# A change to a kernel

A Trainium2 kernel in Tile for eight cores. Each change is traced through the code before it is run; then its result is given, and at the end why.

## The inputs

From the reference program:

~~~python
kernel_name = 'mk_conv_preact_d1_conv_nchw512_r2_c320a2'
_drawn_inputs = setup_float32
def setup_float32(seed: int=0):
    np.random.seed(seed)
    _w = jnp.asarray
    def _rec_inputs():
        import jax
        import jax.numpy as jnp
        _gk = jax.random.key(0)
        x = -9.26e-05 + 0.9999 * jax.random.normal(jax.random.fold_in(_gk, 1), (32, 256, 48, 48), jnp.float32)
        return x
    x = _rec_inputs()
    def _L0_conv_setup():
        import jax, jax.numpy as jnp
        import numpy as np
        K = 3
        M = 4
        key = jax.random.key(0)
        ks = jax.random.split(key, 10)
        N, C, H, W = (32, 256, 48, 48)
        Cm = C // M
        P = 256
        sc = 0.05
        x = jax.random.normal(ks[0], (N, C, H, W), jnp.float32)
        Wc = jax.random.normal(ks[1], (Cm, C), jnp.float32) * sc
        bc = jax.random.normal(ks[2], (Cm,), jnp.float32) * sc
        Wkk = jax.random.normal(ks[3], (K * K,), jnp.float32) * sc
        bkk = jax.random.normal(ks[4], (K * K,), jnp.float32) * sc
        Wck = jax.random.normal(ks[5], (Cm, 2), jnp.float32) * sc
        bck = jax.random.normal(ks[6], (Cm,), jnp.float32) * sc
        b_ad = jax.random.normal(ks[7], (Cm,), jnp.float32) * sc
        Wf = jax.random.normal(ks[8], (P, Cm), jnp.float32) * sc
        bf = jax.random.normal(ks[9], (P,), jnp.float32) * sc
        return {'x': x, 'Wc': Wc, 'bc': bc, 'Wkk': Wkk, 'bkk': bkk, 'Wck': Wck, 'bck': bck, 'b_ad': b_ad, 'Wf': Wf, 'bf': bf}
    _L0_conv_all = _L0_conv_setup()
    _L0_conv_in = {k: v for k, v in _L0_conv_all.items() if k in ('Wc', 'bc', 'Wkk', 'bkk', 'Wck', 'bck', 'b_ad', 'Wf', 'bf')}
    del _L0_conv_all
    return {'x': x, 'L0_conv_Wc': _L0_conv_in['Wc'], 'L0_conv_bc': _L0_conv_in['bc'], 'L0_conv_Wkk': _L0_conv_in['Wkk'], 'L0_conv_bkk': _L0_conv_in['bkk'], 'L0_conv_Wck': _L0_conv_in['Wck'], 'L0_conv_bck': _L0_conv_in['bck'], 'L0_conv_b_ad': _L0_conv_in['b_ad'], 'L0_conv_Wf': _L0_conv_in['Wf'], 'L0_conv_bf': _L0_conv_in['bf']}
def setup_float32(seed=0):
    import zlib
    import numpy as np
    out = dict(_drawn_inputs(seed))
    spreads = {}
    factors = {'L0_conv_bc': 4.168,
     'L0_conv_Wkk': 64.0,
     'L0_conv_bkk': 8.0,
     'L0_conv_b_ad': 8.0,
     'L0_conv_bf': 4.329}
    for name, (base, spread) in spreads.items():
        noise = np.random.default_rng([zlib.crc32(name.encode()), seed]).standard_normal(out[name].shape)
        drawn = base * np.exp(spread * noise) if base else spread * noise
        out[name] = jnp.asarray(drawn.astype(out[name].dtype))
    for name, factor in factors.items():
        out[name] = (out[name] * factor).astype(out[name].dtype)
    return out
def setup_inputs():
    return {k: jnp.asarray(v).astype(jnp.bfloat16) for k, v in setup_float32(0).items()}
~~~

## The kernel

This version passes the check below.

~~~python
import ml_dtypes
import numpy as np
from concourse import mybir
from concourse.libnrt import (
    PhysicalAddress,
    get_dma_mask_from_physical,
    logical_to_physical_core_id,
)
BF = mybir.dt.bfloat16
F32 = mybir.dt.float32
ACT = mybir.ActivationFunctionType
ALU = mybir.AluOpType
AX = mybir.AxisListType
N_ARMS = 512
HW = 2304
W = 48
PR = 16
NP = 3
PN = PR * W
F_ROWS = [(0, 5), (5, 10), (10, 16), (16, 26), (26, 32), (32, 42), (42, 48)]
C_ROWS = [0, 10, 18, 26, 34, 42, 50]
NC = 6
ENGINES_PER_SEND = 8
def input_shard_spec():
    return {"x": (("core_a", "core_b", "hbm"), None, None, None)}
def _route(arm, rank):
    logical = arm.logical - arm.logical % 8 + rank
    phys = logical_to_physical_core_id(logical, arm.node_id_4, trn_type="TRN2")
    pa = PhysicalAddress.from_phys(phys, node_id=arm.node_id_4)
    mask = get_dma_mask_from_physical(arm.pa.phys, phys)
    if mask == 0xFFFF:
        mask = 0xFF00 if arm.logical % 8 == 3 else 0x00FF
    assert bin(mask).count("1") == ENGINES_PER_SEND
    return pa, mask
class Exchange:
    def __init__(self, tc, cc, land):
        self.tc, self.cc, self.land = tc, cc, land
        self.used = 0
        self.handed = {}
    def slot(self, p, k):
        tiles = self.land[p]
        return tiles[k % len(tiles)]
    def needs_credit(self, p, k):
        return k >= 2
    def sem(self):
        self.used += 1
        return self.cc.sems[self.used - 1]
    def step(self, k, src, peers, part, credits=(), first=False):
        cc = self.cc
        view = lambda t: t[:, :] if part is None else t[:, 2 * PN * part : 2 * PN * (part + 1)]
        arrived = {p: self.sem() for p in peers}
        for _, kk in credits:
            if kk not in self.handed:
                self.handed[kk] = self.sem()
        for arm in self.tc.SwitchCoreId([mybir.EngineType.Pool], n=N_ARMS):
            r = arm.logical % 8
            if r == 0:
                if first:
                    cc.wait_entry_barrier(synchronizes=[t[:] for ts in self.land.values() for t in ts])
                for q, kk in credits:
                    pa, mask = _route(arm, q)
                    cc.remote_sem_update(
                        self.handed[kk],
                        pid=pa.pnc,
                        routing_id=pa.rid,
                        dma_engine_mask=mask,
                        release=[self.slot(q, kk)[:]],
                    )
                for p in peers:
                    cc.wait_inc(arrived[p], ENGINES_PER_SEND, acquire=[view(self.slot(p, k))])
            elif r in peers:
                pa, mask = _route(arm, 0)
                if self.needs_credit(r, k) and not part:
                    cc.wait_inc(self.handed[k], ENGINES_PER_SEND, block_collective=True)
                cc.remote_dma(
                    view(self.slot(r, k)),
                    view(src),
                    remote_sem=arrived[r],
                    pid=pa.pnc,
                    routing_id=pa.rid,
                    dma_engine_mask=mask,
                )
def kernel(tc, ins, outs):
    with tc.manual_schedule():
        _kernel(tc, ins, outs)
def _kernel(tc, ins, outs):
    nc = tc.nc
    x, out = ins["x"], outs[0]
    xv = x.rearrange("n (p g) h w -> n p g (h w)", g=2)
    ov = out.rearrange("n (p g) h w -> n p g (h w)", g=2)
    ident_c = nc.inline_tensor(np.eye(128, dtype=ml_dtypes.bfloat16), name="c_ident")
    group_c = nc.inline_tensor(
        np.kron(np.eye(32), np.full((4, 4), 1.0 / (8 * HW))).astype(np.float32), name="c_group"
    )
    ones10_c = nc.inline_tensor(np.array([[1.0] * 10 + [0.0]], dtype=ml_dtypes.bfloat16), name="c_ones10")
    floor_c = nc.inline_tensor(np.array([[0.0]] * 10 + [[1.0]], dtype=np.float32), name="c_floor")
    with (
        tc.sbuf_pool(name="const", bufs=1) as cp,
        tc.sbuf_pool(name="landing", bufs=1) as lp,
        tc.sbuf_pool(name="work", bufs=2) as wp,
        tc.psum_pool(name="ps_f", bufs=2) as pf,
        tc.psum_pool(name="ps_y", bufs=2) as py,
        tc.psum_pool(name="ps_o", bufs=2) as po,
        tc.psum_pool(name="ps_s", bufs=2) as ps,
    ):
        xt = [cp.tile([128, 2 * HW], BF, name=f"xt{k}") for k in range(4)]
        def pieces(t):
            return t[:, :].rearrange("p (j g n) -> p j g n", j=NP, g=2)
        def load(k):
            for j in range(NP):
                nc.sync.dma_start(out=pieces(xt[k])[:, j, :, :], in_=xv[k][:, :, j * PN : (j + 1) * PN])
        load(0)
        col = lambda name: ins[name].rearrange("(p o) -> p o", o=1)
        row = lambda name: ins[name].rearrange("(o f) -> o f", o=1)
        ident = cp.tile([128, 128], BF, name="ident")
        group = cp.tile([128, 128], F32, name="group")
        wc = cp.tile([64, 256], BF, name="wc")
        wf = cp.tile([128, 2, 2, 64], BF, name="wf")
        bf_col = cp.tile([128, 2], BF, name="bf_col")
        wck = cp.tile([64, 2], BF, name="wck")
        cols = cp.tile([64, 2], BF, name="cols")
        brow = cp.tile([1, 128], BF, name="brow")
        ones10 = cp.tile([1, 11], BF, name="ones10")
        floor = cp.tile([11, 1], F32, name="floor")
        sel = cp.tile([11, 9], BF, name="sel")
        wsel = cp.tile([64, 2, 11], BF, name="wsel")
        nc.scalar.dma_start(out=ident[:], in_=ident_c[:, :])
        warm = cp.tile([1, 1], F32, name="warm")
        nc.vector.memset(warm[:], 0.0)
        nc.scalar.activation(warm[:], warm[:], ACT.Sqrt)
        nc.scalar.dma_start(out=wc[:], in_=ins["L0_conv_Wc"][:, :])
        nc.scalar.dma_start(out=group[:], in_=group_c[:, :])
        for d in range(2):
            nc.sync.dma_start(out=wf[:, :, d, :], in_=ins["L0_conv_Wf"].rearrange("(p g) c -> p g c", g=2))
        nc.sync.dma_start(out=bf_col[:], in_=ins["L0_conv_bf"].rearrange("(p g) -> p g", g=2))
        nc.gpsimd.dma_start(out=wck[:], in_=ins["L0_conv_Wck"][:, :])
        nc.gpsimd.dma_start(out=cols[:, 1:2], in_=col("L0_conv_bck"))
        nc.gpsimd.dma_start(out=sel[0:9, :], in_=ident_c[0:9, 0:9])
        nc.gpsimd.dma_start(out=sel[9:10, :], in_=row("L0_conv_Wkk"))
        nc.gpsimd.dma_start(out=sel[10:11, :], in_=row("L0_conv_bkk"))
        nc.gpsimd.memset(wsel[:], 0.0)
        nc.gpsimd.tensor_copy(wsel[:, 0, 0:9], wck[:, 1:2].to_broadcast([64, 9]))
        nc.gpsimd.tensor_copy(wsel[:, 0, 9:11], wck[:, 0:1].to_broadcast([64, 2]))
        nc.gpsimd.tensor_copy(wsel[:, 1, 10:11], cols[:, 1:2])
        nc.gpsimd.dma_start(out=brow[:, 0:64], in_=row("L0_conv_bc"))
        nc.gpsimd.dma_start(out=brow[:, 64:128], in_=row("L0_conv_bc"))
        nc.gpsimd.dma_start(out=ones10[:], in_=ones10_c[:, :])
        nc.gpsimd.dma_start(out=floor[:], in_=floor_c[:, :])
        nc.gpsimd.dma_start(out=cols[:, 0:1], in_=col("L0_conv_b_ad"))
        dummy = cp.tile([128, 512], BF, name="dummy")
        nc.vector.memset(dummy[:], 0.0)
        one = cp.tile([1, 1], BF, name="one")
        nc.vector.memset(one[:], 1.0)
        eps = cp.tile([128, 1], F32, name="eps")
        nc.vector.memset(eps[:], 1e-5)
        fpad = [cp.tile([128, 50, 50], BF, name=f"fpad{i}") for i in range(2)]
        wds = [cp.tile([128, 3, 128], BF, name=f"wd{i}") for i in range(2)]
        vvs = [cp.tile([128, 2, 11], BF, name=f"vv{i}") for i in range(2)]
        mvs = [cp.tile([128, 4, 2], F32, name=f"mv{i}") for i in range(2)]
        for t in fpad:
            nc.vector.memset(t[0:64, 0:50:49, :], 0.0)
            nc.vector.memset(t[64:128, 48:50, :], 0.0)
            nc.vector.memset(t[:, :, 0:50:49], 0.0)
        for t in wds:
            nc.vector.memset(t[64:128, :, 64:128], 0.0)
        for t in vvs:
            nc.vector.memset(t[:, :, 10:11], 0.0)
        for t in mvs:
            nc.vector.memset(t[:], 0.0)
        def warm_pe(n):
            pt = py.tile([128, 512], F32, name="py")
            for _ in range(n):
                nc.tensor.matmul(pt[:, 0:480], lhsT=dummy[:, 0:128], rhs=dummy[:, 0:480], start=True, stop=True)
        wct = cp.tile([128, 2, 2, 64], BF, name="wct")
        wft = cp.tile([128, 2, 128], BF, name="wft")
        fbias = cp.tile([128, 2], F32, name="fbias")
        rml = cp.tile([11, 3, 2, 64], BF, name="rml")
        rmu = cp.tile([11, 3, 64], BF, name="rmu")
        def setup_in():
            pt = ps.tile([128, 2, 64], BF, name="small")
            wcv = wc[:].rearrange("o (p g) -> o g p", g=2)
            for g in range(2):
                nc.tensor.transpose(pt[:, g, :], wcv[:, g, :], ident[0:64, 0:64])
            nc.scalar.copy(wct[:], pt[:].unsqueeze(2).to_broadcast([128, 2, 2, 64]))
        def setup_dyn():
            pw = ps.tile([11, 2, 64], F32, name="small")
            for j in range(2):
                nc.tensor.matmul(pw[:, j, :], lhsT=wsel[:, j, :], rhs=ident[0:64, 0:64], start=True, stop=True)
            w01 = cp.tile([11, 2, 64], F32, name="w01")
            nc.scalar.copy(w01[:], pw[:])
            tmp = cp.tile([11, 9, 64], F32, name="rtmp")
            nc.gpsimd.tensor_tensor(
                tmp[:],
                sel[:].unsqueeze(2).to_broadcast([11, 9, 64]),
                w01[:, 0:1, :].to_broadcast([11, 9, 64]),
                op=ALU.mult,
            )
            for dst, t0 in ((rml[:, :, 0, :], 0), (rml[:, :, 1, :], 6), (rmu[:], 3)):
                nc.gpsimd.tensor_tensor(
                    dst, tmp[:, t0 : t0 + 3, :], w01[:, 1:2, :].to_broadcast([11, 3, 64]), op=ALU.add
                )
        def setup_out():
            for g in range(2):
                pt = ps.tile([128, 128], BF, name="small")
                nc.tensor.transpose(pt[:], wf[:, g, :, :].rearrange("p d c -> p (d c)"), ident[:])
                nc.scalar.copy(wft[:, g, :], pt[:])
        def setup_fbias():
            pt = ps.tile([128, 2], F32, name="small")
            for g in range(2):
                nc.tensor.matmul(pt[:, g : g + 1], lhsT=wft[0:64, g, :], rhs=cols[:, 0:1], start=True, stop=True)
            nc.vector.tensor_tensor(fbias[:], pt[:], bf_col[:], op=ALU.add)
        land = {
            p: [lp.tile([128, 2 * HW], BF, name=f"land{p}_{i}") for i in range(2)]
            for p in range(1, 8)
        }
        class Image:
            def __init__(self, k):
                self.k, self.t, self.x = k, xt[k], pieces(xt[k])
                self.fp, self.wd, self.vv, self.mv = fpad[k % 2], wds[k % 2], vvs[k % 2], mvs[k % 2]
                self.m1 = wp.tile([128, NP, 2, 384], BF, name="m1", bufs=1)
                self.mt = wp.tile([128, 6 * 336], BF, name="mt", bufs=1)
                self.mx = wp.tile([128, NP, 2, 3], F32, name="mx")
                self.pf = {}
                self.py = {}
            def stat(self, j):
                if j == 0:
                    self.ps = ps.tile([128, 2, 96], F32, name="small")
                for i in range(8):
                    nc.tensor.matmul(
                        self.ps[:], lhsT=ident[:], rhs=self.x[:, j, :, i * 96 : (i + 1) * 96], start=j + i == 0, stop=j + i == 9
                    )
                junk = wp.tile([128, 2 * PN], BF, name="junk", bufs=1)
                a = 2 * PN * j
                n = PN if self.k == 0 and j == 1 else 2 * PN
                nc.scalar.activation(junk[:, :n], self.t[:, a : a + n], ACT.Square, accum_out=self.mv[:, j, 1:2])
                nc.vector.tensor_tensor(self.m1[:, j], self.x[:, j, :, 0:384], self.x[:, j, :, 384:768], op=ALU.max)
                if n == PN:
                    xs = self.t[:, a + n : a + 2 * n]
                    nc.vector.scalar_tensor_tensor(
                        self.mt[:, 0:n], xs, 1.0, xs, op0=ALU.mult, op1=ALU.mult, accum_out=self.mv[:, 3, 1:2]
                    )
            def sums_end(self):
                if self.k == 0:
                    nc.vector.tensor_reduce(self.mv[:, 2, 0:1], self.ps[:], axis=AX.XY, op=ALU.add)
                else:
                    nc.vector.tensor_reduce(self.mv[:, 0:2, 0], self.ps[:], axis=AX.X, op=ALU.add)
            def channel_sums(self):
                if self.k:
                    return self.mv[:, 0:2, 0]
                t = wp.tile([128, 2], F32, name="csum", bufs=1)
                nc.vector.tensor_reduce(t[:], self.ps[:], axis=AX.X, op=ALU.add)
                return t[:]
            def maxima(self, steps):
                m = lambda off, n: self.mt[:, off : off + 6 * n].rearrange("p (a n) -> p a n", a=6)
                lv = [self.m1[:].rearrange("p j g n -> p (j g) n"), m(0, 192), m(6 * 192, 96), m(6 * 288, 48)]
                for i in steps:
                    if i < 3:
                        n = 192 >> i
                        nc.vector.tensor_tensor(lv[i + 1], lv[i][:, :, 0:n], lv[i][:, :, n : 2 * n], op=ALU.max)
                    else:
                        nc.vector.tensor_reduce(
                            self.mx[:].rearrange("p j g b -> p (j g b)"),
                            lv[3].rearrange("p a (b w) -> p (a b) w", w=16),
                            axis=AX.X,
                            op=ALU.max,
                        )
            def scale(self):
                pg = ps.tile([128, 2], F32, name="small")
                js = (0, 1, 3, 2) if self.k == 0 else (0, 1, 2)
                for j in js:
                    nc.tensor.matmul(pg[:], lhsT=group[:], rhs=self.mv[:, j, :], start=j == 0, stop=j == 2)
                k0 = self.k == 0
                if k0:
                    setup_out()
                    warm_pe(6)
                    self.maxima(range(1, 2))
                gm = wp.tile([128, 2], F32, name="gm")
                nvar = wp.tile([128, 1], F32, name="nvar")
                rstd = wp.tile([128, 1], F32, name="rstd")
                nm = wp.tile([128, 2], BF, name="nm")
                nc.vector.tensor_copy(gm[:], pg[:])
                nc.vector.scalar_tensor_tensor(nvar[:], gm[:, 0:1], gm[:, 0:1], gm[:, 1:2], op0=ALU.mult, op1=ALU.subtract)
                nc.vector.tensor_scalar(nvar[:], nvar[:], 0.0, -1.0, op0=ALU.min, op1=ALU.mult)
                nc.scalar.activation(rstd[:], nvar[:], ACT.Sqrt, bias=eps[:])
                nc.vector.tensor_scalar(nm[:, 0:1], gm[:, 0:1], -1.0, None, op0=ALU.mult)
                csum = self.channel_sums()
                nc.vector.scalar_tensor_tensor(nm[:, 1:2], gm[:, 0:1], -1.0, nm[:, 0:1], op0=ALU.mult, op1=ALU.subtract)
                if not k0:
                    nc.vector.tensor_scalar(self.vv[:, :, 9], csum, 1.0 / HW, gm[:, 0:1], op0=ALU.mult, op1=ALU.subtract)
                nc.vector.reciprocal(rstd[:], rstd[:])
                self.ws = wp.tile([128, 2, 128], BF, name="ws")
                nc.vector.tensor_scalar(
                    self.ws[:].rearrange("p g c -> p (g c)"), wct[:].rearrange("p g d c -> p (g d c)"), rstd[:], None, op0=ALU.mult
                )
                if k0:
                    self.maxima(range(2, 3))
                    nc.vector.tensor_scalar(self.vv[:, :, 9], csum, 1.0 / HW, gm[:, 0:1], op0=ALU.mult, op1=ALU.subtract)
                    self.maxima(range(3, 4))
                nc.vector.tensor_scalar(
                    self.vv[:, :, 0:9].rearrange("p g (j b) -> p j g b", j=NP), self.mx[:], gm[:, 0:1], None, op0=ALU.subtract
                )
                self.nm = nm
            def start(self):
                pb = ps.tile([128, 1], F32, name="small")
                pgk = ps.tile([11, 128], F32, name="small")
                nc.tensor.matmul(pb[:], lhsT=brow[:], rhs=one[:], start=True, stop=False)
                nc.tensor.matmul(pgk[:], lhsT=ones10[:], rhs=brow[:], start=True, stop=False)
                for g in range(2):
                    for j in range(2):
                        nc.tensor.matmul(pb[:], lhsT=self.ws[:, g, :], rhs=self.nm[:, j : j + 1], start=False, stop=g + j == 2)
                self.f_mm(0)
                self.f_mm(1)
                for g in range(2):
                    nc.tensor.matmul(pgk[:], lhsT=self.vv[:, g, :], rhs=self.ws[:, g, :], start=False, stop=g == 1)
                self.fb = wp.tile([128, 1], F32, name="fb")
                nc.scalar.copy(self.fb[:], pb[:])
                self.gk = wp.tile([11, 128], BF, name="gk")
                nc.vector.tensor_scalar(self.gk[:], pgk[:], floor[:], None, op0=ALU.max)
                self.f_act(0)
                self.f_act(1, vector=True)
            def dyn(self):
                pl = ps.tile([128, 3, 128], F32, name="small")
                pu = ps.tile([128, 3, 64], F32, name="small")
                nc.tensor.matmul(pl[:].rearrange("p a b -> p (a b)"), lhsT=self.gk[:], rhs=rml[:].rearrange("p a b c -> p (a b c)"), start=True, stop=True)
                nc.tensor.matmul(pu[:].rearrange("p a b -> p (a b)"), lhsT=self.gk[:], rhs=rmu[:].rearrange("p a b -> p (a b)"), start=True, stop=True)
                nc.scalar.activation(self.wd[0:64, :, :], pl[0:64], ACT.Relu)
                nc.vector.tensor_scalar(self.wd[64:128, :, 0:64], pu[64:128], 0.0, None, op0=ALU.max)
            def f_mm(self, c):
                a, b = F_ROWS[c]
                j, n = a // PR, (b - a) * W
                o = (a - j * PR) * W
                pt = pf.tile([128, 480], F32, name="pf")
                for g in range(2):
                    nc.tensor.matmul(pt[:, :n], lhsT=self.ws[:, g, :], rhs=self.x[:, j, g, o : o + n], start=g == 0, stop=g == 1)
                self.pf[c] = pt
            def f_act(self, c, vector=False):
                a, b = F_ROWS[c]
                v = self.pf[c][:, : (b - a) * W].rearrange("p (r w) -> p r w", w=W)
                for h, up in ((slice(0, 64), 1), (slice(64, 128), 0)):
                    dst = self.fp[h, a + up : b + up, 1:49]
                    if vector:
                        nc.vector.tensor_scalar(dst, v[h], self.fb[h, :], 0.0, op0=ALU.add, op1=ALU.max)
                    else:
                        nc.scalar.activation(dst, v[h], ACT.Relu, bias=self.fb[h, :])
            def conv(self, c, fill=2):
                a, b = C_ROWS[c], C_ROWS[c + 1]
                pt = py.tile([128, 512], F32, name="py")
                for _ in range(fill):
                    nc.tensor.matmul(pt[:, 0:480], lhsT=dummy[:, 0:128], rhs=dummy[:, 0:480], start=True, stop=True)
                for s in range(3):
                    nc.tensor.matmul(pt[:, : (b - a) * W], lhsT=self.wd[:, s, :], rhs=self.fp[:, a:b, s : s + W], start=s == 0, stop=s == 2)
                self.py[c] = pt
            def y_act(self, c):
                a, b = C_ROWS[c], C_ROWS[c + 1]
                if c == 0:
                    self.yc = wp.tile([128, HW], BF, name="yc", bufs=1)
                lo, hi = max(a, 2), min(b, 48)
                pt = self.py[c]
                nc.scalar.copy(self.yc[0:64, a * W : hi * W], pt[0:64, 0 : (hi - a) * W])
                nc.scalar.copy(self.yc[64:128, (lo - 2) * W : (b - 2) * W], pt[64:128, (lo - a) * W : (b - a) * W])
            def finish(self, c):
                cs = slice(c * 384, (c + 1) * 384)
                for g in range(2):
                    pt = po.tile([128, 384], F32, name="po")
                    nc.tensor.matmul(pt[:], lhsT=wft[:, g, :], rhs=self.yc[:, cs], start=True, stop=True)
                    xs = self.x[:, c // 2, g, (c % 2) * 384 : (c % 2 + 1) * 384]
                    nc.vector.scalar_tensor_tensor(xs, pt[:], fbias[:, g : g + 1], xs, op0=ALU.add, op1=ALU.add)
        with tc.collective(
            replica_groups=[list(range(8))],
            shared_outs=[t[:] for ts in land.values() for t in ts],
            sems=7 * 12 + 3,
        ) as cc:
            ex = Exchange(tc, cc, land)
            pid = nc.sync.partition_id()
            def store(n, src, j, h=None):
                a, b = (0, PN) if h is None else (h * PN // 2, (h + 1) * PN // 2)
                nc.sync.dma_start(
                    out=ov[n][:, :, j * PN + a : j * PN + b], in_=pieces(src)[:, j, :, a:b], cond=pid == 0
                )
            P = (1, 4, 2, 5, 3, 6, 7)
            def sent(k, j):
                store(k, im.t, j, 1 if k + j == 0 else None)
                credits = [(p, k) for p in (1, 4, 2, 5, 3, 6, 7) if ex.needs_credit(p, k)]
                ex.step(k, im.t, P, j, credits=credits if j == 0 else [], first=k + j == 0)
                for p in P:
                    store(4 * p + k, ex.slot(p, k), j)
            im = Image(0)
            warm_pe(6)
            im.stat(0)
            im.stat(1)
            nc.vector.memset(xt[1][0:1, 0:1], 0.0)
            load(1)
            setup_dyn()
            setup_in()
            im.stat(2)
            im.maxima(range(1))
            im.sums_end()
            load(2)
            load(3)
            im.scale()
            im.start()
            warm_pe(2)
            im.dyn()
            im.conv(0, fill=0)
            im.f_mm(2)
            for k in range(4):
                nxt = Image(k + 1) if k < 3 else None
                last = nxt is None
                d = 1 if k == 0 else 0
                for c in range(NC):
                    im.y_act(c)
                    if c == 0:
                        im.f_act(2, vector=k == 0)
                        im.f_mm(3)
                        if k == 0:
                            setup_fbias()
                        im.finish(0)
                        im.f_act(3)
                        im.conv(1)
                        if k == 0:
                            store(0, im.t, 0, 0)
                        im.f_mm(4)
                    elif c == 1:
                        im.conv(2)
                        im.finish(1)
                        im.f_act(4)
                        im.f_mm(5)
                        im.f_act(5)
                    elif c == 2:
                        im.conv(3)
                        im.finish(2)
                        im.f_mm(6)
                    elif c == 3:
                        im.conv(4)
                        im.f_act(6)
                        if not (last or d):
                            nxt.scale()
                        im.finish(3)
                    elif c == 4:
                        im.conv(5)
                        if not last:
                            nxt.start() if not d else nxt.scale()
                        im.finish(4)
                    else:
                        if not last:
                            nxt.dyn() if not d else nxt.start()
                        im.finish(5)
                        if not last:
                            if d:
                                nxt.dyn()
                            nxt.f_mm(2)
                            nxt.conv(0)
                    if not last:
                        for j in ({1: (0,), 2: (1,), 3: (2,)} if d else {0: (0,), 1: (1, 2)}).get(c, ()):
                            nxt.stat(j)
                        if c == (3 if d else 1):
                            nxt.maxima(range(0, 2))
                            nxt.sums_end()
                            nxt.maxima(range(2, 4))
                    if c % 2:
                        sent(k, c // 2)
                im = nxt
~~~

## The check

Each version is built for the chip and then run in the instruction-level simulator with its race detector on. The run must end, and the outputs must be finite and agree with the reference within bounds. A version can fail by a data race, a semaphore race, a deadlock, NaN or inf, wrong values, a read of memory that it has not written, or a refusal by the build. The simulator fills memory that was never written with NaN and refuses most reads of bytes that still belong to an earlier tile. Tile gives a tile its slot at its first write; tiles of one tag take their slots in the order in which the code first writes them, while other ready work may be reordered; a deadlock over slots is found when the kernel is built.

## Change 1, to the kernel above

~~~diff
--- before.py
+++ after.py
@@ -21,6 +21,7 @@
 C_ROWS = [0, 10, 18, 26, 34, 42, 50]
 NC = 6
 ENGINES_PER_SEND = 8
+ORDER = (1, 4, 2, 5, 3, 6, 7)
 def input_shard_spec():
     return {"x": (("core_a", "core_b", "hbm"), None, None, None)}
 def _route(arm, rank):
@@ -37,18 +38,25 @@
         self.tc, self.cc, self.land = tc, cc, land
         self.used = 0
         self.handed = {}
+        self.arrived = {}
     def slot(self, p, k):
         tiles = self.land[p]
         return tiles[k % len(tiles)]
     def needs_credit(self, p, k):
         return k >= 2
+    def groups(self, k):
+        return tuple((p,) for p in ORDER) if k == 0 else ((1, 4), (2, 5), (3, 6, 7))
     def sem(self):
         self.used += 1
         return self.cc.sems[self.used - 1]
     def step(self, k, src, peers, part, credits=(), first=False):
         cc = self.cc
         view = lambda t: t[:, :] if part is None else t[:, 2 * PN * part : 2 * PN * (part + 1)]
-        arrived = {p: self.sem() for p in peers}
+        for group in self.groups(k):
+            key = (k if k < 2 else 1, part, group)
+            if key not in self.arrived:
+                self.arrived[key] = self.sem()
+        arrived = {p: (group, self.arrived[k if k < 2 else 1, part, group]) for group in self.groups(k) for p in group}
         for _, kk in credits:
             if kk not in self.handed:
                 self.handed[kk] = self.sem()
@@ -66,8 +74,12 @@
                         dma_engine_mask=mask,
                         release=[self.slot(q, kk)[:]],
                     )
-                for p in peers:
-                    cc.wait_inc(arrived[p], ENGINES_PER_SEND, acquire=[view(self.slot(p, k))])
+                for group in self.groups(k):
+                    cc.wait_inc(
+                        arrived[group[0]][1],
+                        ENGINES_PER_SEND * len(group),
+                        acquire=[view(self.slot(p, k)) for p in group],
+                    )
             elif r in peers:
                 pa, mask = _route(arm, 0)
                 if self.needs_credit(r, k) and not part:
@@ -75,7 +87,7 @@
                 cc.remote_dma(
                     view(self.slot(r, k)),
                     view(src),
-                    remote_sem=arrived[r],
+                    remote_sem=arrived[r][1],
                     pid=pa.pnc,
                     routing_id=pa.rid,
                     dma_engine_mask=mask,
@@ -368,7 +380,7 @@
         with tc.collective(
             replica_groups=[list(range(8))],
             shared_outs=[t[:] for ts in land.values() for t in ts],
-            sems=7 * 12 + 3,
+            sems=3 * 7 + 3 * 3 + 2,
         ) as cc:
             ex = Exchange(tc, cc, land)
             pid = nc.sync.partition_id()
@@ -377,10 +389,10 @@
                 nc.sync.dma_start(
                     out=ov[n][:, :, j * PN + a : j * PN + b], in_=pieces(src)[:, j, :, a:b], cond=pid == 0
                 )
-            P = (1, 4, 2, 5, 3, 6, 7)
+            P = ORDER
             def sent(k, j):
                 store(k, im.t, j, 1 if k + j == 0 else None)
-                credits = [(p, k) for p in (1, 4, 2, 5, 3, 6, 7) if ex.needs_credit(p, k)]
+                credits = [(p, k) for p in ORDER if ex.needs_credit(p, k)]
                 ex.step(k, im.t, P, j, credits=credits if j == 0 else [], first=k + j == 0)
                 for p in P:
                     store(4 * p + k, ex.slot(p, k), j)
~~~

### Trace

1. The diff, hunk by hunk.
 - `ORDER = (1, 4, 2, 5, 3, 6, 7)` becomes a module constant.
 - `Exchange` gains the dict `self.arrived` and `groups(k)`: seven single-peer groups for k = 0, and `((1, 4), (2, 5), (3, 6, 7))` otherwise.
 - `step` takes arrival semaphores from that dict by `(k if k < 2 else 1, part, group)`, so k = 1, 2, 3 share them.
 - Rank 0 waits once per group for `ENGINES_PER_SEND * len(group)` and acquires several landing views.
 - The sender takes `arrived[r][1]` as its remote semaphore.
 - `sems` goes from 87 to `3 * 7 + 3 * 3 + 2`, which is 32.
 - `P` and the credit list use `ORDER`. No tile, PSUM bank, pool tag, or compute instruction is touched.

2. Names and shapes. `arrived[p]` is now a pair `(group, sem)`. The wait uses `arrived[group[0]][1]` and the send uses `arrived[r][1]`, so both pick the semaphore object. `elif r in peers` runs with r from 1 to 7, and each rank is in exactly one group: 1,4 / 2,5 / 3,6,7 covers seven ranks with none repeated. No key is missing, because the loop before the comprehension fills the same keys.

3. Count of semaphores. At k = 0, parts 0, 1, 2 take 7 each, so `used` goes 7, 14, 21. At k = 1 the three parts take 3 each: 24, 27, 30. At k = 2 the keys `(1, part, group)` already exist, so no arrival semaphore is taken, and `handed[2]` makes 31. At k = 3 `handed[3]` makes 32, index 31 of a list of 32. The old constant was 87 with 84 + 2 = 86 taken, so one was spare. Could the spare have been needed by `wait_entry_barrier`? Its call names no semaphore and the code only reaches `cc.sems` through `sem()`; nothing printed uses the 87th. The list fits exactly.

4. First trips, k = 0. `groups(0)` gives `(1,)`, `(4,)`, and so on, so each wait is for 8 × 1 = 8 on its own semaphore, acquiring one view. These are the counts and semaphores of the earlier code in the same order. k = 0 keys begin with 0, and k = 1 keys with 1.
 That separation matters: `needs_credit` is `k >= 2`, so a fast peer may send k = 1 while rank 0 still waits for k = 0. The two images use different semaphores and different slots (`k % 2`), so an early k = 1 increment cannot meet a k = 0 wait.

5. Middle trip, k = 1, part 0. Peer 1 sends with 8 engines into `land1_1`, peer 4 into `land4_1`, both incrementing the semaphore of `(1, 0, (1, 4))`. Rank 0 waits for 16. Can 16 be reached before both pieces land? Each piece supplies exactly 8 (`assert bin(mask).count("1") == ENGINES_PER_SEND`), so 16 needs all of both, provided that no third transfer feeds this semaphore yet. The third group is 3 × 8 = 24 for 3, 6, 7, with the same argument. Parts differ in the key, so part 1 sent early by peer 1 cannot fill part 0's count.
 The Trainium skill, on DMA, warns that two DMAs in flight sharing a semaphore can make an intermediate count pass early, and that only the full count means landed. Here the wait is on the full sum, not an intermediate.

6. The reuse: can k = 2 part 0 of peer 1 add to `(1, 0, (1, 4))` before peer 4's k = 1 piece is in? Then 8 + 8 from peer 1 alone would release rank 0 too soon. On the sender, k = 2 part 0 first executes `cc.wait_inc(self.handed[k], ENGINES_PER_SEND, block_collective=True)` on Pool.
 `handed[2]` is raised only by rank 0's `remote_sem_update` in `step(2, ..., 0)`. On rank 0's Pool that arm comes after `step(1, ..., 0)`, `step(1, ..., 1)` and `step(1, ..., 2)`, each of which ends with waits for 16, 16 and 24. So the credit leaves only once every k = 1 piece from every peer, all parts, has been counted. The wait is made by the issuing sequencer before dispatch, and the skill's DMA page says that is where semaphore waits happen, so this order does not rest on DMA completion order. The path closes for part 0.

7. Parts 1 and 2 of k = 2 have no credit wait (`and not part`). They follow part 0's credit wait in the same peer's Pool program, so they issue after it too. Their semaphores `(1, 1, ...)` and `(1, 2, ...)` were consumed by rank 0 at k = 1 before the credit. Closed by the same line.

8. Last trip, k = 3. `handed[3]` is a separate semaphore, sent at the head of `step(3, ..., 0)`, after the three k = 2 steps' waits on rank 0. The peer's k = 3 increments therefore follow rank 0's k = 2 waits. One group semaphore for (1, 4) thus sees 16, then 16, then 16 increments: a running 48, each batch separated by a wait and a credit. For (3, 6, 7) it is 24, 48, 72.

9. How does `wait_inc` treat a semaphore used before? If it tested an absolute value, the k = 2 wait for 16 would pass at once on the leftover 16 and stores would read stale slots. The printed name and argument state an increment, and the passing code calls it with 8 for each transfer; the lines of `wait_inc` are left out. A running target or a subtraction both work: a subtraction after the wait precedes the credit on the same queue, so no next-image increment can collide with it. The arms of `SwitchCoreId` do not add: one core executes one arm per step. This is the remaining uncertainty.

10. Landing memory. k = 2 writes `land*_0`, last read by k = 0 stores. The credit keeps `release=[self.slot(q, kk)[:]]`, the whole tile, so those stores still gate it. k = 3 does the same for `land*_1`. The acquire list for a group has views of 2 or 3 distinct tiles, all of the same part, and the stores `store(4 * p + k, ex.slot(p, k), j)` come after. Every view in `P` is acquired by one of the groups, so no store reads an unacquired slot. Passing a list of several views has a form already present in `synchronizes=[...]`.

11. Could the grouping deadlock? Rank 0 at k = 1 waits for peers that need no credit. At k = 2 it issues all seven credits before any group wait, since the credit loop stands above the wait loop. A peer's send depends on its own compute and on that credit. The credits need stores of k − 2, which need the earlier acquisitions only. There is no cycle; a group wait only delays peer 1's store until peer 4 is in.

12. Wrong engine masks: `_route` is untouched, so 8 increments per send and per credit remain. The credit waits stay at 8, one credit per peer, on that peer's own copy of `handed[k]`.

13. Weighing. The riskiest access is the reuse of `(1, part, group)` by images 2 and 3. It is closed by `cc.wait_inc(self.handed[k], ...)` together with the position of the credits after all waits of the previous image on rank 0's Pool. Grouped counts need every increment, the semaphore total is exact, and memory gating is unchanged. What stays open is only the unseen treatment of a reused semaphore; if that failed it would be as a semaphore race. The forecast is a pass.

Verdict before the run: it passes the check (chance of passing: 80 in 100).

### Result

The version failed with a semaphore race.

~~~text
concourse.bass_interp.WorkerRaceCondition: Worker process crashed during simulation: 1 (exit code 1)
Worker 1 raised bass_rust.SemaphoreRace: SP (I-53126) waits for semaphore $122 collective_21_88 >= 16, which can be met by core 4 (I-3435) (incremented it to 8), core 1 (I-3440) (incremented it to 16) and also by core 1 (I-5600) (incremented it to 24), core 4 (I-5586) (incremented it to 32): on hardware the wait may pass after either.
~~~

## Trying a fix

SP on core 0 waits for 16 on collective_21_88, likely `(1, 0, (1, 4))`. I-3435 and I-3440 raise it to 16; I-5600 and I-5586, the next image's sends, can raise it too. `cc.wait_inc` executes nothing here; stores from the acquired views wait. The image 2 credit releases `land*_0`, so it follows image 0's stores, not image 1's arrivals or SP's wait on them. Image 2 is thus ordered after neither. The change's key `k if k < 2 else 1` set this off, for every part and group. A repair must let a semaphore return only behind a credit that follows its wait. The credit for k = 3 releases `land*_1`, after image 1's stores; keying by `k % 2` matches that. Blocking waits or a wider release would instead tie image 2 to image 1's arrivals.

~~~diff
--- before.py
+++ after.py
@@ -54,8 +54,8 @@
         view = lambda t: t[:, :] if part is None else t[:, 2 * PN * part : 2 * PN * (part + 1)]
         for group in self.groups(k):
-            key = (k if k < 2 else 1, part, group)
+            key = (k % 2, part, group)
             if key not in self.arrived:
                 self.arrived[key] = self.sem()
-        arrived = {p: (group, self.arrived[k if k < 2 else 1, part, group]) for group in self.groups(k) for p in group}
+        arrived = {p: (group, self.arrived[k % 2, part, group]) for group in self.groups(k) for p in group}
         for _, kk in credits:
             if kk not in self.handed:
@@ -381,5 +381,5 @@
             replica_groups=[list(range(8))],
             shared_outs=[t[:] for ts in land.values() for t in ts],
-            sems=3 * 7 + 3 * 3 + 2,
+            sems=3 * 7 + 2 * 3 * 3 + 2,
         ) as cc:
             ex = Exchange(tc, cc, land)
~~~

Image 2 gets nine semaphores of its own, since its groups differ from image 0's single-peer groups. Only images 1 and 3 share. Each peer's image 3 send follows its credit, which follows the stores of all parts of its `land*_1` slot and so their waits for 16 or 24. The total is 21 + 18 + 2 = 41, below the earlier 87. The remaining risk is a wait on a shared semaphore that sits outside the stores. Chance of passing: 88 in 100.

The patched version passed the check.

The pass bears out the pairing of images 1 and 3; the patched version was not run on a chip. The patch cures the fault and adds no order. It gives up sharing for image 2: 41 semaphores instead of 32. "A repair must let a semaphore return only behind a credit that follows its wait" is too narrow: order after the counted increments would also do, as with `block_collective=True` on the arrival waits.

## Why change 1 failed

The rule: an increment that a wait did not count is safe when it is ordered after that wait or after the increments that it counted. Before the change every transfer had its own arrival semaphore, so the credits had only slots to protect, and `release=[self.slot(q, kk)[:]]` did that.

On a chip harm is possible by the code (not run): if core 4 lags an image, core 1's two transfers supply 8 + 8 and `land4_1` is stored early. The Trainium skill's DMA page warns of such early fills.

The trace in hindsight. Step 6 went wrong: "each of which ends with waits for 16, 16 and 24. So the credit leaves only once every k = 1 piece from every peer, all parts, has been counted." It assumed that the arrival `wait_inc` runs on Pool. The printed code has two forms: the sender passes `block_collective=True`, while the arrival wait passes only `acquire=`. That contrast called for asking what the plain form holds back.

Step 10 had the needed fact: the credit's release for k = 2 covers `land*_0`, last read by image 0's stores. Setting it beside image 1's `land*_1` shows the missing edge.

Steps 7, 8 and 13 inherit the error. Step 8's "each batch separated by a wait and a credit" fails between k = 1 and k = 2, and likewise between k = 2 and k = 3, where `handed[3]` releases `land*_1` while image 2 lands in `land*_0`. Step 5's proviso, that no third transfer feeds the semaphore yet, was the right question. Step 9 looked for the risk in target arithmetic, and its "a subtraction after the wait precedes the credit on the same queue" is false for the same reason as step 6. The total of 32 semaphores in step 3 is right for the change; the patched version takes 41.

To carry over. When arrival semaphores are shared across images, check that the later transfer is ordered after the earlier wait or after the increments which that wait counted. A credit gives that order when it releases a buffer whose readers waited on that same semaphore, and so does a blocking wait placed before the credit; a `wait_inc` without `block_collective=True` does not by itself order the credits that follow it.
